# A change to a kernel

A Trainium2 kernel in Tile for eight cores. Each change is traced through the code before it is run; then its result is given, and at the end why.

## The inputs

From the reference program:

~~~python
kernel_name = 'mk_perceiver_d1_seqx_r2_f9faf3'
~~~

The reference program's inputs, by name, type and shape, before any split over the cores:

~~~text
x: bfloat16 [16, 64, 512]
ctx_1024: bfloat16 [16, 512, 512]
L0_xattn_Wq: bfloat16 [512, 1024]
L0_xattn_bq: bfloat16 [1024]
L0_xattn_Wk: bfloat16 [512, 1024]
L0_xattn_bk: bfloat16 [1024]
L0_xattn_Wv: bfloat16 [512, 1024]
L0_xattn_bv: bfloat16 [1024]
L0_xattn_Wo: bfloat16 [1024, 512]
L0_xattn_bo: bfloat16 [512]
L0_xattn_ln_gamma: bfloat16 [512]
L0_xattn_ln_beta: bfloat16 [512]
L0_attn_Wq: bfloat16 [512, 512]
L0_attn_bq: bfloat16 [512]
L0_attn_Wk: bfloat16 [512, 512]
L0_attn_bk: bfloat16 [512]
L0_attn_Wv: bfloat16 [512, 512]
L0_attn_bv: bfloat16 [512]
L0_attn_Wo: bfloat16 [512, 512]
L0_attn_bo: bfloat16 [512]
L0_ffn_W1: bfloat16 [8, 512, 2048]
L0_ffn_b1: bfloat16 [8, 2048]
L0_ffn_W2: bfloat16 [8, 2048, 512]
L0_ffn_b2: bfloat16 [8, 512]
L0_ffn_Wr: bfloat16 [512, 8]
L0_ffn_br: bfloat16 [8]
~~~

## The kernel

This version passes the check below. Parts that the changes do not touch are left out, as marked.

~~~python
import numpy as np
import concourse.bass as bass
import concourse.tile as tile
from concourse import mybir
from concourse.libnrt import (
    PhysicalAddress,
    get_dma_mask_from_physical,
    logical_to_physical_core_id,
)
BF = mybir.dt.bfloat16
F32 = mybir.dt.float32
I32 = mybir.dt.int32
# ... lines 13 to 25 left out
def _consts():
    import ml_dtypes
    ident = np.eye(128)
# ... lines 29 to 32 left out
    cb = np.concatenate([ident, tri, ones, iota, pair], axis=1).astype(ml_dtypes.bfloat16)
# ... lines 34 to 44 left out
    first = (np.arange(128) // 16 % 2 == 0).astype(float)
    half = np.stack([first * s, (1 - first) * s], axis=1)
    row = np.concatenate([128 * np.arange(1, 4), np.arange(1, 6)])
    cf = np.concatenate([rope, half, np.tile(row[None], (128, 1))], axis=1).astype(np.float32)
    return cb, cf
def _route(arm, targets):
    first = arm.logical - arm.logical % 8
# ... lines 52 to 68 left out
def kernel(tc, ins, outs):
# ... lines 70 to 72 left out
    cb_d = nc.inline_tensor(cb_np, name="cb_table")
# ... lines 74 to 78 left out
    with contextlib.ExitStack() as st:
        const = st.enter_context(tc.tile_pool(name="const", bufs=1))
        wpool = st.enter_context(tc.tile_pool(name="wpool", bufs=1))
        keep = st.enter_context(tc.tile_pool(name="keep", bufs=1))
        small = st.enter_context(tc.tile_pool(name="small", bufs=4))
# ... lines 84 to 86 left out
        wall = keep.tile([128, 4, 8], F32, name="wall")
        prt = keep.tile([128, 4, 512], BF, name="prt")
        fin = keep.tile([128, 8, 512], BF, name="fin")
        cb = const.tile([128, 514], BF, name="cb")
        cf = const.tile([128, 266], F32, name="cf")
        ident, tri, ones, iota = (cb[:, i * 128 : (i + 1) * 128] for i in range(4))
        pair2 = cb[:, 512:514]
        xin = keep.tile([128, 512], BF, name="xin")
# ... lines 95 to 108 left out
        cc = st.enter_context(
            tc.collective(replica_groups=groups, shared_outs=[xall[:], wall[:], prt[:], fin[:]], sems=6)
        )
        bpos = {}
        def bias_rows(eng, col, items):
            off = 0
            for nm, rows, ap in items:
                eng.dma_start(out=brow[off : off + rows, col, :], in_=ap)
                bpos[nm] = col * 128 + off
# ... lines 118 to 124 stand in the diff
            nc.scalar, 0,
            [(nm, 8, row_view(nm)) for nm in ("L0_xattn_bq", "L0_xattn_bk")],
        )
        nc.sync.dma_start(out=wk[:, :, 0:256], in_=wk_v[:, :, 0:256])
        nc.sync.dma_start(out=xin[:], in_=ins["x"].rearrange("b s d -> (b s) d"))
# ... lines 130 to 135 left out
        nc.sync.dma_start(out=cb[:, 128:514], in_=cb_d[:, 128:514])
# ... lines 137 to 141 left out
        aw = {}
        def load_aw(nm):
            t = wpool.tile([128, 4, 512], BF, name="a" + nm)
            nc.sync.dma_start(
                out=t[:], in_=ins["L0_attn_" + nm].rearrange("(k p) n -> p k n", p=128)
            )
            aw[nm] = t
        rowb = const.tile([128, 512], BF, name="rowb")
        nc.gpsimd.memset(rowb[:], 0.0)
        sel = const.tile([128, 4, 128], BF, name="sel")
        nc.gpsimd.memset(sel[:], 0.0)
        for i in range(4):
            nc.gpsimd.memset(sel[32 * i : 32 * i + 1, i, :], 1.0)
# ... lines 155 to 158 left out
        gb = const.tile([128, 2, 512], BF, name="gb")
# ... lines 160 to 182 left out
        b2_t = const.tile([8, 512], BF, name="b2_t")
        nc.sync.dma_start(out=b2_t[:], in_=ins["L0_ffn_b2"])
        wm = wpool.tile([128, 4, 8192], BF, name="wm")
# ... lines 186 to 194 left out
        def keep_warm(dst, n):
            for _ in range(n):
                nc.tensor.matmul(
                    dst, lhsT=zero[:, 0:128], rhs=zero[:], start=True, stop=True,
                    skip_group_check=True,
                )
        def ln_stats(chunks, between=None):
            stt = small.tile([128, 2, 6], F32, name="stt")
            for i, c in enumerate(chunks):
                nc.vector.bn_stats(out=stt[:, i, :], in_=c)
                if between is not None:
                    between(i)
            return ln_rstd(stt[:, 0 : len(chunks), :])
        def ln_rstd(stats):
            mv = small.tile([128, 2], F32, name="mv")
            nc.vector.bn_aggr(out=mv[:], in_=stats)
            lnv = small.tile([128, 1], F32, name="lnv")
            nc.scalar.activation(out=lnv[:], in_=mv[:, 1:2], func=ACT.Ln, bias=eps[:])
            rstd = small.tile([128, 1], F32, name="rstd")
            nc.scalar.activation(out=rstd[:], in_=lnv[:], func=ACT.Exp, scale=-0.5)
            return mv, rstd
        def normalize(dst, src, mv, rstd):
            nc.vector.tensor_scalar(
                out=dst, in0=src, scalar1=mv[:, 0:1], scalar2=rstd[:],
                op0=ALU.subtract, op1=ALU.mult,
            )
        x1 = keep.tile([128, 512], F32, name="x1")
        with (
            ph1,
            contextlib.ExitStack() as st1,
            tc.tile_pool(name="xa", bufs=1) as xa,
            tc.tile_pool(name="xw", bufs=3) as xw,
            tc.tile_pool(name="pp", bufs=3, space=bass.MemoryType.PSUM) as pp,
            tc.tile_pool(name="pt", bufs=3, space=bass.MemoryType.PSUM) as ptp,
            tc.tile_pool(name="ps", bufs=2, space=bass.MemoryType.PSUM) as psp,
        ):
            ctxT = xa.tile([128, 4, 1024], BF, name="ctxT")
            def ctx_transpose(r):
# ... lines 233 to 239 stand in the diff
            bt = const.tile([128, 256], F32, name="bt")
            bq8 = const.tile([128, 8], F32, name="bq8")
            xnT = xa.tile([128, 4, 128], BF, name="xnT")
            def bias_transpose(col):
                bt_ps = ptp.tile([128, 128], BF, name="bt_ps", tag="tr")
                nc.tensor.transpose(bt_ps[:], brow[:, col, :], ident)
                nc.vector.tensor_copy(out=bt[:, col * 128 : col * 128 + 128], in_=bt_ps[:])
            def x_transpose():
                tp = ptp.tile([128, 4, 128], BF, name="tp", tag="tr")
                for k in range(4):
                    nc.tensor.transpose(tp[:, k, :], xnb[:, k * 128 : (k + 1) * 128], ident)
                nc.vector.tensor_scalar_mul(out=xnT[:], in0=tp[:], scalar1=0.125)
            def q_proj(jj):
# ... lines 253 to 262 left out
                for h in range(2):
                    pr = slice(64 * h, 64 * h + 64)
                    nc.vector.tensor_tensor(
                        out=qbd[pr, jj * 4 : jj * 4 + 4, :, 64 * h : 64 * h + 64],
                        in0=qp[pr, :, :, :],
                        in1=bq8[pr, jj * 4 : jj * 4 + 4].unsqueeze(2).unsqueeze(3).to_broadcast([64, 4, 2, 64]),
                        op=ALU.add,
                    )
            PTs = {}
# ... lines 272 to 278 stand in the diff
                    nc.tensor.matmul(
                        kp[:],
                        lhsT=wk[:, k, j * 128 : (j + 1) * 128],
                        rhs=ctxT[:, k, b * 512 : (b + 1) * 512],
# ... lines 283 to 288 stand in the diff
                    out=kc[:], in_=kp[:], func=ACT.Identity, bias=bt[:, c0 : c0 + 1]
                )
                kcs[i] = kc
            def scores(i):
                b, j = divmod(i, 8)
                sp = psp.tile([128, 512], F32, name="sp", tag="s")
                nc.tensor.matmul(sp[:], lhsT=qbd[:, j, b, :], rhs=kcs.pop(i)[:], start=True, stop=True)
                nmax = small.tile([128, 1], F32, name="nmax")
# ... lines 297 to 299 left out
                P = xw.tile([128, 512], BF, name="P")
                rs = small.tile([128, 1], F32, name="rs")
# ... lines 302 to 304 left out
                ri = small.tile([128, 1], F32, name="ri")
# ... lines 306 to 308 left out
            def p_transpose(i):
                b, j = divmod(i, 8)
                P = Ps.pop(i)
                pt = ptp.tile([128, 4, 128], BF, name="ptt", tag="tr")
                for kt in range(4):
                    nc.tensor.transpose(pt[:, kt, :], P[:, kt * 128 : (kt + 1) * 128], ident)
# ... lines 315 to 319 left out
            def p_ctx(b, hf, c):
# ... lines 321 to 329 left out
                (nc.vector.tensor_copy if c % 2 else nc.scalar.copy)(
                    out=pcT[:, c, 4 * hf : 4 * hf + 4, :, b, :],
                    in_=pc[:].rearrange("p (j h q) -> p j h q", j=4, h=2),
                )
            oT = xa.tile([128, 8, 128], BF, name="oT")
# ... lines 335 to 350 stand in the diff
                    in0=op_[:],
                    in1=bt[:, c0 + 4 * jj : c0 + 4 * jj + 4].unsqueeze(2).to_broadcast([128, 4, 128]),
                    op=ALU.add,
                )
# ... lines 355 to 362 stand in the diff
            xn = xa.tile([128, 512], F32, name="xn")
            nc.gpsimd.tensor_scalar(
# ... lines 365 to 383 stand in the diff
            nc.gpsimd.tensor_add(out=x1[:], in0=xin[:], in1=gb[:, 1, :])
            res = xn
            halves = (slice(0, 256), slice(256, 512))
            o_proj(1)
            yps = [pp.tile([128, 256], F32, name="yp", tag="big") for _ in halves]
            for jj in range(2):
                for yp, cs in zip(yps, halves):
                    if jj == 0:
                        nc.tensor.matmul(
                            yp[:], lhsT=sel[:, 0, :], rhs=rowb[:, cs], start=True, stop=False,
                        )
                    for j in range(4 * jj, 4 * jj + 4):
# ... lines 396 to 419 stand in the diff
        ordered = {mybir.EngineType.PE, mybir.EngineType.DVE, mybir.EngineType.Activation}
        def send_to_die(*parts):
            for arm in tc.SwitchCoreId([mybir.EngineType.Pool]):
                me = arm.logical % 8
                tg = [4 * (me // 4) + t for t in range(4)]
                for src, dst, sem in parts:
                    cc.remote_dma_fused(
                        [
# ... lines 428 to 432 left out
                            for t, (rid, pnc, m) in enumerate(_route(arm, tg))
                        ]
                    )
        with (
            tc.tile_pool(name="sa", bufs=1) as sa,
            tc.tile_pool(name="qps", bufs=3, space=bass.MemoryType.PSUM) as qps,
            tc.tile_pool(name="sps", bufs=1, space=bass.MemoryType.PSUM) as sps,
            tc.tile_pool(name="tps", bufs=1, space=bass.MemoryType.PSUM) as tps,
            tc.manual_schedule(engines=ordered),
        ):
            S = sps.tile([128, 4, 512], F32, name="S2")
            qr = sa.tile([128, 2, 2, 128], BF, name="qr")
            qm = sa.tile([128, 2, 2, 2, 128], BF, name="qm")
            k2 = sa.tile([128, 2, 2, 128], BF, name="k2")
            vbd = sa.tile([128, 2, 8, 66], BF, name="vbd")
            bvb = sa.tile([128, 4, 128], BF, name="bvb")
            c0 = bpos["L0_attn_bv"]
            nc.gpsimd.tensor_copy(
                out=bvb[:], in_=bt[:, c0 : c0 + 4].unsqueeze(2).to_broadcast([128, 4, 128])
            )
            nc.gpsimd.memset(vbd[:], 0.0)
            nc.gpsimd.tensor_copy(
# ... lines 455 to 460 stand in the diff
            nc.gpsimd.tensor_copy(out=wr32[:], in_=wr[:])
            nc.gpsimd.tensor_sub(
                out=db1[:], in0=bt[:, cb1 + 16 : cb1 + 32], in1=bt[:, cb1 : cb1 + 16]
            )
            nc.gpsimd.memset(kk[:, 0:1], 0.0)
            nc.gpsimd.memset(kk[:, 1:2], 1.0)
            mv, rstd = ln_stats([x1[:]])
            xnb = sa.tile([128, 512], BF, name="xnb2")
            normalize(xnb[:], x1[:], mv, rstd)
            rc_ps = qps.tile([128, 2, 8], F32, name="rc_ps", tag="q")
# ... lines 471 to 473 left out
            keep_warm(S[:, 0, :], 8)
            rc = sa.tile([128, 2, 8], F32, name="rc")
            nc.scalar.mul(out=rc[:, 0, :], in_=rc_ps[:, 0, :], mul=-1.0)
            nc.scalar.copy(out=rc[:, 1, :], in_=rc_ps[:, 1, :])
            xnT = sa.tile([128, 4, 192], BF, name="xnT2")
            tp = tps.tile([128, 4, 128], BF, name="tp2", tag="t")
            for k in range(4):
                nc.tensor.transpose(tp[:, k, :], xnb[:, k * 128 : (k + 1) * 128], ident)
            nc.vector.tensor_copy(out=xnT[:, :, 0:128], in_=tp[:])
            nc.scalar.copy(out=xnT[:, :, 128:192], in_=tp[:, :, 0:64])
            qk = {}
            for i, nm in ((2, "Wq"), (3, "Wk")):
                ps = qps.tile([128, 2, 2, 128], F32, name="qk_ps", tag="q")
                for par in range(2):
                    for jj in range(2):
                        cols = bass.ds(256 * jj + par, 128, 2)
                        nc.tensor.matmul(
                            ps[:, par, jj, :], lhsT=rowb[:, cols], rhs=sel[:, i, :], start=True, stop=False
                        )
                        for k in range(4):
                            nc.tensor.matmul(
                                ps[:, par, jj, :],
                                lhsT=aw[nm][:, k, cols],
                                rhs=xnT[:, k, 0:128],
# ... lines 498 to 510 stand in the diff
                        op=ALU.mult,
                    )
                if nm == "Wk":
                    nc.vector.tensor_scalar_mul(
                        out=qm[:, 0, :, :, :], in0=qr[:], scalar1=cf[:, 256:257]
                    )
                dst = qr if nm == "Wq" else k2
                for par in range(2):
                    nc.vector.tensor_add(
                        out=dst[:, par, :, :].rearrange("p j t -> p (j t)"),
# ... lines 521 to 527 stand in the diff
                for k in range(4):
                    nc.tensor.matmul(
                        vp[:],
                        lhsT=xnT[:, k, 64 * sw : 64 * sw + 128],
                        rhs=aw["Wv"][:, k, :],
# ... lines 533 to 536 left out
                for h in range(2):
                    pr = slice(64 * h, 64 * h + 64)
                    nc.scalar.copy(
                        out=vbd[pr, (h + sw) % 2, :, 32 * h : 32 * h + 32], in_=vv[pr, :, h, :]
                    )
            for hs in range(2):
                for jj in range(2):
                    for par in range(2):
                        for b in range(2):
                            bs = slice(64 * b, 64 * b + 64)
                            for r in range(4):
                                pr = slice(32 * r, 32 * r + 32)
                                c0 = (2 * jj + hs) * 64
                                nc.tensor.matmul(
                                    S[bs, r, c0 : c0 + 64],
                                    lhsT=qm[pr, hs, par, jj, bs],
                                    rhs=k2[pr, par, jj, bs],
                                    start=par == 0,
# ... lines 555 to 561 stand in the diff
            ET = sa.tile([128, 8, 128], BF, name="ET")
            zr = sa.tile([128, 8, 2], F32, name="zr")
            On = sa.tile([128, 8, 2, 32], BF, name="On")
            cT = sa.tile([128, 4, 128], BF, name="cT")
            for jj in range(2):
                Sj = S[:, :, 128 * jj : 128 * jj + 128].rearrange("p r (h n) -> p r h n", h=2)
                nc.vector.tensor_reduce(out=mx[:, jj, :, :], in_=Sj, axis=AX.X, op=ALU.max)
                nc.vector.tensor_tensor(
# ... lines 570 to 572 left out
                    op=ALU.subtract,
# ... lines 574 to 579 left out
            tp8 = tps.tile([128, 8, 128], BF, name="tp3", tag="t")
            ops = {}
            def e_transpose(jj):
                tp = tp8[:, 4 * jj : 4 * jj + 4, :]
                for r in range(4):
                    nc.tensor.transpose(tp[:, r, :], E[:, 4 * jj + r, :], ident)
                (nc.scalar.copy if jj else nc.vector.tensor_copy)(
                    out=ET[:, 4 * jj : 4 * jj + 4, :], in_=tp
                )
            def av(jj):
                ops = qps.tile([128, 4, 66], F32, name="ops", tag="q")
                for r in range(4):
                    for b in range(2):
                        bs = slice(64 * b, 64 * b + 64)
                        nc.tensor.matmul(
                            ops[bs, r, :], lhsT=ET[:, 4 * jj + r, bs], rhs=vbd[:, b, 4 * jj + r, :],
                            start=True, stop=True,
                        )
                rs4 = slice(4 * jj, 4 * jj + 4)
                nc.vector.reciprocal(out=zr[:, rs4, :], in_=ops[:, :, 64:66])
                nc.vector.tensor_tensor(
                    out=On[:, rs4, :, :].rearrange("p r h d -> p (r h) d"),
                    in0=ops[:, :, 0:64].rearrange("p r (h d) -> p r h d", h=2),
                    in1=zr[:, rs4, :].unsqueeze(3).to_broadcast([128, 4, 2, 32]),
                    op=ALU.mult,
                )
            def o_transpose(jj):
                tp = tps.tile([128, 2, 128], BF, name="tpo", tag="t")
                for i in range(2):
                    nc.tensor.transpose(
                        tp[:, i, :],
                        On[:, 4 * jj + 2 * i : 4 * jj + 2 * i + 2, :, :].rearrange("p r h d -> p (r h d)"),
                        ident,
                    )
# ... lines 614 to 665 stand in the diff
                out=lg[:], in0=lt[:], scalar=rstd[:], in1=rc[:, 1, :], op0=ALU.mult, op1=ALU.add
            )
            nm = small.tile([128, 1], F32, name="nm")
            nc.vector.tensor_reduce(out=nm[:], in_=lg[:], axis=AX.X, op=ALU.max, negate=True)
            ex = small.tile([128, 8], F32, name="ex")
            nc.scalar.activation(out=ex[:], in_=lg[:], func=ACT.Exp, bias=nm[:])
            nc.scalar.preload_act_table_set("gelu_and_others")
            t8 = small.tile([128, 8], F32, name="t8")
            nc.vector.max(out=t8[:], in_=lg[:])
            we = small.tile([128, 8], F32, name="we")
            wsum = small.tile([128, 1], F32, name="wsum")
            nc.vector.scalar_tensor_tensor(
                out=we[:], in0=lg[:], scalar=t8[:, 1:2], in1=ex[:],
                op0=ALU.is_ge, op1=ALU.mult, accum_out=wsum[:],
            )
            wrc = small.tile([128, 1], F32, name="wrc")
# ... lines 682 to 695 stand in the diff
        with (
            tc.tile_pool(name="fm", bufs=1) as fm,
            tc.tile_pool(name="fw", bufs=3) as fw,
            tc.tile_pool(name="acc", bufs=1, space=bass.MemoryType.PSUM) as accp,
            tc.tile_pool(name="gp", bufs=1, space=bass.MemoryType.PSUM) as gp,
# ... lines 701 to 711 stand in the diff
            pp_ = gp.tile([128, 5, 2], F32, name="pp_", tag="g")
            nc.tensor.matmul(pp_[:], lhsT=tri, rhs=m[:, 4:9, :], start=True, stop=False)
            for d in range(1, 5):
                nc.tensor.matmul(
                    pp_[:], lhsT=ones, rhs=m[:, 4 - d : 9 - d, :], start=False, stop=d == 4
                )
            mb = fm.tile([128, 4, 2], F32, name="mb")
            nc.vector.tensor_scalar(
                out=mb[:], in0=m[:, 4:8, :], scalar1=-BIG, scalar2=BIG, op0=ALU.mult, op1=ALU.add
            )
            posb = fm.tile([128, 2, 4], BF, name="posb")
            nc.vector.tensor_tensor(
                out=posb[:].rearrange("p e s -> p s e"), in0=pp_[:, 0:4, :], in1=mb[:], op=ALU.add
            )
            cnt = fm.tile([128, 2], F32, name="cnt")
            acc = [accp.tile([128, 512], F32, name=f"acc{s}") for s in range(4)]
            def one_hot(posk, wk):
                P = fw.tile([128, 4, 128], BF, name="Pg")
                Pw = fw.tile([128, 4, 128], BF, name="Pw")
# ... lines 731 to 738 left out
                nc.gpsimd.tensor_tensor(
                    out=Pw[:], in0=P[:], in1=wk.unsqueeze(2).to_broadcast(shp), op=ALU.mult,
                )
                return P, Pw
            def gather(P, Pw):
                xsel = fw.tile([128, 4, 128], BF, name="xsel")
                g = [
                    gp.tile([128, 2, 128], F32, name="gx", tag="g"),
                    hpp.tile([128, 2, 128], F32, name="gx2", tag="hp_"),
                ]
                for s2 in range(2):
                    for d2 in range(2):
                        for s in (2 * s2, 2 * s2 + 1):
                            for i in range(2):
                                dt = 2 * d2 + i
                                nc.tensor.matmul(
                                    g[d2][:, i, :], lhsT=xall[:, s, dt * 128 : (dt + 1) * 128],
                                    rhs=P[:, s, :], start=s == 0 and i == 0, stop=s == 3,
                                    skip_group_check=True,
                                )
                nc.vector.tensor_copy(out=xsel[:, 0:2, :], in_=g[0][:])
                nc.scalar.copy(out=xsel[:, 2:4, :], in_=g[1][:])
                ct_ps = gp.tile([128, 4, 128], BF, name="ct_ps", tag="g")
                for s in range(4):
                    nc.tensor.transpose(ct_ps[:, s, :], Pw[:, s, :], ident)
# ... lines 764 to 770 stand in the diff
                    hp_ = hpp.tile([128, 4, 128], F32, name="hp_", tag="hp_")
                    for i in range(4):
                        ht = 4 * h4 + i
                        for k in range(4):
                            nc.tensor.matmul(
                                hp_[:, i, :], lhsT=w1f(k, ht), rhs=xsel[:, k, :],
                                start=k == 0, stop=k == 3,
                            )
# ... lines 779 to 792 stand in the diff
                        skip_group_check=True,
                    )
            def own_expert(e):
# ... lines 796 to 802 stand in the diff
            hcnt = fm.tile([128, 2], F32, name="hcnt")
            dpos = fm.tile([128, 4], F32, name="dpos")
            dw = fm.tile([128, 4], F32, name="dw")
            it2 = fm.tile([128, 5], F32, name="it2")
            nit = fm.tile([128, 2], F32, name="nit")
            nii = fm.tile([128, 1], I32, name="nii")
            def overflow_setup():
                nc.vector.tensor_tensor(
                    out=ov[:],
                    in0=cnt[:].unsqueeze(2).to_broadcast([128, 2, 3]),
                    in1=cf[:, 258:261].unsqueeze(1).to_broadcast([128, 2, 3]),
                    op=ALU.is_gt,
                )
                nc.vector.tensor_reduce(out=hcnt[:], in_=ov[:], axis=AX.X, op=ALU.add)
                nc.vector.tensor_sub(out=dpos[:], in0=pos[:, 1, :], in1=pos[:, 0, :])
                nc.vector.tensor_sub(out=dw[:], in0=wown[:, :, 1], in1=wown[:, :, 0])
            def overflow_count():
                nc.vector.tensor_add(out=nit[:, 0:1], in0=hcnt[:, 0:1], in1=hcnt[:, 1:2])
                nc.vector.tensor_scalar(
                    out=it2[:], in0=cf[:, 261:266], scalar1=nit[:, 0:1], scalar2=None, op0=ALU.is_lt
                )
                nc.vector.tensor_reduce(out=nit[:, 1:2], in_=it2[:], axis=AX.X, op=ALU.add)
                nc.vector.tensor_copy(out=nii[:], in_=nit[:, 1:2])
            def piece_params(kt):
                ek = fw.tile([128, 1], F32, name="ek")
# ... lines 828 to 830 left out
                eki = fw.tile([128, 1], I32, name="eki")
                nc.vector.tensor_copy(out=eki[:], in_=ek[:])
                er = nc.values_load(
                    eki[0:1, 0:1], engines=[mybir.EngineType.PE], min_val=0, max_val=1,
                    skip_runtime_bounds_check_because="the result of a comparison",
                )
                noff = fw.tile([128, 1], F32, name="noff")
                nc.vector.scalar_tensor_tensor(
                    out=noff[:], in0=ek[:], scalar=hcnt[:, 0:1], in1=kt, op0=ALU.mult, op1=ALU.subtract
                )
                nc.vector.tensor_scalar(
                    out=noff[:], in0=noff[:], scalar1=128.0, scalar2=-128.0, op0=ALU.mult, op1=ALU.add
                )
                posf = fw.tile([128, 4], F32, name="posf")
                posk = fw.tile([128, 4], BF, name="posk")
                wk_ = fw.tile([128, 4], F32, name="wk_")
                nc.vector.scalar_tensor_tensor(
                    out=posf[:], in0=dpos[:], scalar=ek[:], in1=pos[:, 0, :], op0=ALU.mult, op1=ALU.add
                )
                nc.vector.tensor_scalar_add(out=posk[:], in0=posf[:], scalar1=noff[:])
                nc.vector.scalar_tensor_tensor(
                    out=wk_[:], in0=dw[:], scalar=ek[:], in1=wown[:, :, 0], op0=ALU.mult, op1=ALU.add
                )
                P, Pw = one_hot(posk[:], wk_[:])
                b1k = fw.tile([128, 16], F32, name="b1k")
                nc.vector.scalar_tensor_tensor(
                    out=b1k[:], in0=db1[:], scalar=ek[:], in1=bt[:, cb1 : cb1 + 16],
                    op0=ALU.mult, op1=ALU.add,
                )
                def w(which, a, b):
# ... lines 861 to 867 stand in the diff
            g0 = gather(*one_hot(posb[:, 0, :], wown[:, :, 0]))
            pos = fm.tile([128, 2, 4], F32, name="pos")
            nc.vector.tensor_tensor(
                out=pos[:].rearrange("p e s -> p s e"), in0=pp_[:, 0:4, :], in1=mb[:], op=ALU.add
# ... lines 872 to 875 left out
            P, Pw, ex2 = piece_params(kk[:, 0:1])
            overflow_count()
            nit_v = nc.values_load(
                nii[0:1, 0:1], min_val=0, max_val=5,
# ... lines 880 to 888 stand in the diff
                ffn(*g3, ex3, False)
                nc.vector.tensor_scalar_add(out=kk[:, 1:2], in0=kk[:, 1:2], scalar1=1.0)
            for cs in halves:
                for s in range(4):
                    (nc.vector.tensor_copy if s % 2 else nc.scalar.copy)(
                        out=ps_[:, s, cs], in_=acc[s][:, cs]
                    )
        send_to_die(
            (lambda t: ps_[:, t, halves[0]], lambda q: prt[:, q, halves[0]], 2),
            (lambda t: ps_[:, t, halves[1]], lambda q: prt[:, q, halves[1]], 3),
        )
        fo = late.tile([128, 512], BF, name="fo")
# ... lines 901 to 914 stand in the diff
                    first = arm.logical - me
                    ph = logical_to_physical_core_id(first, arm.node_id_4 & 1, trn_type="TRN2")
                    pa = PhysicalAddress.from_phys(ph)
                    full = get_dma_mask_from_physical(arm.pa.phys, ph)
                    mk = sum(1 << e for e in [e for e in range(16) if full >> e & 1][:8])
                    cc.remote_dma_fused(
                        [
                            bass.RemoteDMATransfer(
                                dma_engine_mask=mk,
                                srcs=[fo[:, cs]],
                                dsts=[
                                    bass.Dst(
                                        fin[:, me, cs], rid=pa.rid, pnc=pa.pnc,
# ... lines 928 to 933 left out
                    if me == 0:
                        cc.wait_inc(cc.sems[4 + i], 64, acquire=[fin[:, :, cs]])
                        store.dma_start(
                            out=out.rearrange("(r b) s d -> (b s) r d", b=2)[:, :, cs],
                            in_=fin[:, :, cs],
                        )
~~~

## The check

Each version is built for the chip and then run in the instruction-level simulator with its race detector on. The run must end, and the outputs must be finite and agree with the reference within bounds. A version can fail by a data race, a semaphore race, a deadlock, NaN or inf, wrong values, a read of memory that it has not written, or a refusal by the build. The simulator fills memory that was never written with NaN and refuses most reads of bytes that still belong to an earlier tile. Tile gives a tile its slot at its first write; tiles of one tag take their slots in the order in which the code first writes them, while other ready work may be reordered; a deadlock over slots is found when the kernel is built.

## Change 1, to the kernel above

~~~diff
--- before.py
+++ after.py
@@ -118,7 +118,8 @@
                 off += rows
         def row_view(nm):
             return ins[nm].rearrange("(r f) -> r f", f=128)
-        nc.sync.dma_start(out=cb[:, 0:128], in_=cb_d[:, 0:128])
+        base = nc.vector.snap((nc.vector.partition_id() % 4) * 2, min_val=0, max_val=6)
+        nc.scalar.dma_start(out=cb[:, 0:128], in_=cb_d[:, 0:128])
         nc.sync.dma_start(out=ctxn[:, 0:2, :], in_=ctx_v[:, 0:2, :])
         nc.scalar.dma_start(out=ctxn[:, 2:4, :], in_=ctx_v[:, 2:4, :])
         bias_rows(
@@ -233,7 +234,7 @@
                 tp = ptp.tile([128, 4, 128], BF, name="tp", tag="tr")
                 for k in range(4):
                     nc.tensor.transpose(tp[:, k, :], ctxn[:, r, k * 128 : (k + 1) * 128], ident)
-                copy = (nc.vector.tensor_copy, nc.scalar.copy)[r % 2]
+                copy = nc.scalar.copy if r in (2, 5, 7) else nc.vector.tensor_copy
                 copy(out=ctxT[:, :, r * 128 : (r + 1) * 128], in_=tp[:])
             st1.enter_context(tc.manual_schedule(engines={mybir.EngineType.PE}))
             keep_warm(pp.tile([128, 512], F32, name="warm_ps", tag="big")[:], 6)
@@ -272,7 +273,7 @@
             pcT = xa.tile([128, 4, 8, 2, 2, 64], BF, name="pcT")
             kcs = {}
             Ps = {}
-            def k_proj(i):
+            def k_proj(i, between=None):
                 b, j = divmod(i, 8)
                 kp = pp.tile([128, 512], F32, name="kp", tag="big")
                 for k in range(4):
@@ -283,6 +284,8 @@
                         start=k == 0,
                         stop=k == 3,
                     )
+                if between is not None:
+                    between()
                 kc = xw.tile([128, 512], BF, name="kc", bufs=4)
                 c0 = bpos["L0_xattn_bk"] + j
                 nc.scalar.activation(
@@ -335,16 +338,17 @@
             def o_proj(jj):
                 c0 = bpos["L0_xattn_bv"]
                 op_ = pp.tile([128, 4, 128], F32, name="op_", tag="big")
-                for j in range(4):
-                    for c in range(4):
+                for c in range(4):
+                    for j in range(4):
                         for h in range(2):
                             n0 = (4 * jj + j) * 128 + 64 * h
                             nc.tensor.matmul(
                                 op_[64 * h : 64 * h + 64, j, :],
                                 lhsT=wv[:, c, n0 : n0 + 64],
                                 rhs=pcT[:, c, 4 * jj + j, h, :, :],
-                                start=c == 0,
+                                start=c == 0 and j == 0,
                                 stop=c == 3,
+                                skip_group_check=True,
                             )
                 nc.vector.tensor_tensor(
                     out=oT[:, 4 * jj : 4 * jj + 4, :],
@@ -355,8 +359,6 @@
             K, S, T, C, Q, PC = k_proj, scores, p_transpose, ctx_transpose, q_proj, p_ctx
             for r in range(4):
                 C(r)
-            bias_transpose(0)
-            nc.vector.tensor_scalar_mul(bq8[:], bt[:, 0:8], 0.125)
             mv, rstd = ln_stats([xin[:]])
             xnb = xa.tile([128, 512], BF, name="xnb")
             normalize(xnb[:], xin[:], mv, rstd)
@@ -365,19 +367,20 @@
                 out=xn[:], in0=xin[:], scalar1=mv[:, 0:1], scalar2=rstd[:],
                 op0=ALU.subtract, op1=ALU.mult,
             )
-            K(0), K(1), K(2), x_transpose(), Q(0), K(3), S(0), K(4), S(1), C(4), Q(1)
+            K(0, lambda: bias_transpose(0))
+            nc.vector.tensor_scalar_mul(bq8[:], bt[:, 0:8], 0.125)
+            K(1), x_transpose(), K(2), Q(0), K(3), K(4), S(0), S(1), C(4), Q(1)
             K(5), S(2), C(5), S(3), T(0), K(6), S(4), C(6), T(1)
             K(7), S(5), C(7), T(2), bias_transpose(1), S(6), T(3)
             K(8), PC(0, 0, 0), S(7), T(4)
             K(9), PC(0, 0, 1), S(8), T(5)
             K(10), PC(0, 0, 2), S(9), T(6)
             K(11), PC(0, 0, 3), S(10), T(7), T(8)
-            K(12), PC(0, 1, 0), S(11), T(9)
-            K(13), PC(0, 1, 1), S(12), T(10)
-            K(14), PC(0, 1, 2), S(13), T(11)
-            K(15), PC(0, 1, 3), S(14), T(12)
-            PC(1, 0, 0), S(15), T(13)
-            PC(1, 0, 1), T(14), PC(1, 0, 2), PC(1, 0, 3), T(15)
+            K(12), S(11), T(9), K(13), S(12), T(10), K(14), S(13), T(11)
+            K(15), S(14), T(12), PC(0, 1, 0), S(15), T(13), PC(0, 1, 1), T(14)
+            PC(0, 1, 2), PC(0, 1, 3), T(15)
+            for c in range(4):
+                PC(1, 0, c)
             o_proj(0)
             for c in range(4):
                 PC(1, 1, c)
@@ -396,24 +399,28 @@
                         nc.tensor.matmul(
                             yp[:], lhsT=oT[:, j, :], rhs=wo[:, j, cs], start=False, stop=j == 7,
                         )
-            for yp, cs in zip(yps, halves):
-                nc.vector.tensor_add(out=res[:, cs], in0=xn[:, cs], in1=yp[:])
             keep_warm(psp.tile([128, 512], F32, name="warm_ps", tag="s")[:], 8)
-            mv, rstd = ln_stats([res[:, 0:256], res[:, 256:512]])
-            nc.vector.scalar_tensor_tensor(
-                out=res[:], in0=res[:], scalar=mv[:, 0:1], in1=gb[:, 0, :],
-                op0=ALU.subtract, op1=ALU.mult,
-            )
-            nc.vector.scalar_tensor_tensor(
-                out=x1[:], in0=res[:], scalar=rstd[:], in1=x1[:], op0=ALU.mult, op1=ALU.add
-            )
+            with tc.manual_schedule(engines={mybir.EngineType.DVE}):
+                stt = small.tile([128, 2, 6], F32, name="stt")
+                for i, (yp, cs) in enumerate(zip(yps, halves)):
+                    nc.vector.tensor_add(out=res[:, cs], in0=xn[:, cs], in1=yp[:])
+                    nc.vector.bn_stats(out=stt[:, i, :], in_=res[:, cs])
+                mv, rstd = ln_rstd(stt[:])
+                nc.vector.scalar_tensor_tensor(
+                    out=res[:], in0=res[:], scalar=mv[:, 0:1], in1=gb[:, 0, :],
+                    op0=ALU.subtract, op1=ALU.mult,
+                )
+                nc.vector.scalar_tensor_tensor(
+                    out=x1[:], in0=res[:], scalar=rstd[:], in1=x1[:], op0=ALU.mult, op1=ALU.add
+                )
         late = st.enter_context(tc.tile_pool(name="late", bufs=1))
-        x2h = keep.tile([128, 512], BF, name="x2h")
-        x2l = keep.tile([128, 512], BF, name="x2l")
         xs = xin
         wsm = keep.tile([128, 8], F32, name="wsm")
         x2 = late.tile([128, 512], F32, name="x2")
         wT = late.tile([8, 128], BF, name="wT")
+        wsb = late.tile([128, 8], BF, name="wsb")
+        m = late.tile([128, 9, 2], BF, name="m")
+        nc.gpsimd.memset(m[:], 0.0)
         db1 = late.tile([128, 16], F32, name="db1")
         kk = late.tile([128, 2], F32, name="kk")
         cb1 = bpos["b1"]
@@ -455,6 +462,8 @@
                 out=vbd[:, :, :, 64:66].rearrange("p b h c -> p (b h) c"),
                 in_=pair2.unsqueeze(1).to_broadcast([128, 16, 2]),
             )
+            cfb = sa.tile([128, 256], BF, name="cfb")
+            nc.gpsimd.tensor_copy(out=cfb[:], in_=cf[:, 0:256])
             id32 = sa.tile([128, 128], F32, name="id32")
             nc.gpsimd.tensor_copy(out=id32[:], in_=ident)
             wr32 = sa.tile([128, 4, 8], F32, name="wr32")
@@ -498,13 +507,18 @@
                                 start=False,
                                 stop=k == 3,
                             )
+                raw = sa.tile([128, 2, 4, 64], BF, name=f"raw_{i}")
+                nc.scalar.copy(
+                    out=raw[:].rearrange("p a b n -> p (a b n)"),
+                    in_=ps[:].rearrange("p a b n -> p (a b n)"),
+                )
                 t0 = sa.tile([128, 2, 4, 64], BF, name=f"t0_{i}")
                 t1 = sa.tile([128, 2, 4, 64], BF, name=f"t1_{i}")
                 for t, c in ((t0, 0), (t1, 128)):
                     nc.vector.tensor_tensor(
                         out=t[:],
-                        in0=ps[:].rearrange("p par j (b n) -> p par (j b) n", b=2),
-                        in1=cf[:, c : c + 128]
+                        in0=raw[:],
+                        in1=cfb[:, c : c + 128]
                         .rearrange("p (par n) -> p par n", par=2)
                         .unsqueeze(2)
                         .to_broadcast([128, 2, 4, 64]),
@@ -521,7 +535,7 @@
                         in0=t0[:, par, :, :].rearrange("p j t -> p (j t)"),
                         in1=t1[:, 1 - par, :, :].rearrange("p j t -> p (j t)"),
                     )
-                if nm == "Wq":
+                if nm == "Wk":
                     nc.scalar.mul(out=qm[:, 1, :, :, :], in_=qr[:], mul=cf[:, 257:258])
             for sw in range(2):
                 vp = qps.tile([128, 512], F32, name="v2p", tag="q")
@@ -555,7 +569,14 @@
                                     stop=par == 1,
                                     tile_position=(32 * r, 64 * b),
                                 )
-            keep_warm(qps.tile([128, 512], F32, name="warm_q", tag="q")[:], 5)
+            yps = [qps.tile([128, 256], F32, name="yp2", tag="q") for _ in halves]
+            for yp, cs in zip(yps, halves):
+                nc.tensor.matmul(yp[:], lhsT=sel[:, 1, :], rhs=rowb[:, cs], start=True, stop=False)
+                for j in range(4):
+                    nc.tensor.matmul(
+                        yp[:], lhsT=bvb[:, j, :], rhs=aw["Wo"][:, j, cs], start=False, stop=False
+                    )
+            keep_warm(qps.tile([128, 512], F32, name="warm_q", tag="q")[:], 2)
             mx = sa.tile([128, 2, 4, 2], F32, name="mx")
             Pf = sa.tile([128, 2, 4, 2, 64], F32, name="Pf")
             E = sa.tile([128, 8, 128], BF, name="E")
@@ -614,52 +635,44 @@
                 (nc.vector.tensor_copy if jj else nc.scalar.copy)(
                     out=cT[:, 2 * jj : 2 * jj + 2, :], in_=tp[:]
                 )
-            def wo_const(i):
-                nc.tensor.matmul(
-                    S[:, i, 0:256], lhsT=sel[:, 1, :], rhs=rowb[:, halves[i]], start=True, stop=False
-                )
-                for j in range(4):
-                    nc.tensor.matmul(
-                        S[:, i, 0:256], lhsT=bvb[:, j, :], rhs=aw["Wo"][:, j, halves[i]],
-                        start=False, stop=False,
-                    )
             def wo_part(i, js):
                 for j in js:
                     nc.tensor.matmul(
-                        S[:, i, 0:256], lhsT=cT[:, j, :], rhs=aw["Wo"][:, j, halves[i]],
+                        yps[i][:], lhsT=cT[:, j, :], rhs=aw["Wo"][:, j, halves[i]],
                         start=False, stop=j == 3,
                     )
-            e_transpose(0), wo_const(0), av(0), e_transpose(1), wo_const(1), av(1)
+            e_transpose(0), av(0), e_transpose(1), av(1)
             o_transpose(0), wo_part(0, (0, 1)), o_transpose(1), wo_part(1, (0, 1))
             wo_part(0, (2, 3)), wo_part(1, (2, 3))
             x2T = sa.tile([128, 4, 128], F32, name="x2T")
-            lp = qps.tile([128, 8], F32, name="lp", tag="q")
+            xts = [
+                tps.tile([128, 2, 128], F32, name="xt0", tag="t"),
+                qps.tile([128, 2, 128], F32, name="xt1", tag="q"),
+            ]
+            lp = S[:, 0, 0:8]
             stt = small.tile([128, 2, 6], F32, name="stt")
             for i, cs in enumerate(halves):
-                nc.vector.tensor_add(out=x2[:, cs], in0=S[:, i, 0:256], in1=x1[:, cs])
+                nc.vector.tensor_add(out=x2[:, cs], in0=yps[i][:], in1=x1[:, cs])
             for i, cs in enumerate(halves):
-                for k in (2 * i, 2 * i + 1):
+                for k in range(2):
                     nc.tensor.transpose(
-                        S[:, 2 + i, (k % 2) * 128 : (k % 2) * 128 + 128],
-                        x2[:, k * 128 : (k + 1) * 128], id32[:],
+                        xts[i][:, k, :], x2[:, (2 * i + k) * 128 : (2 * i + k + 1) * 128], id32[:]
                     )
                 nc.vector.bn_stats(out=stt[:, i, :], in_=x2[:, cs])
-                nc.scalar.copy(
-                    out=x2T[:, 2 * i : 2 * i + 2, :].rearrange("p k t -> p (k t)"),
-                    in_=S[:, 2 + i, 0:256],
-                )
+            nc.scalar.copy(out=x2T[:, 0:2, :], in_=xts[0][:])
+            mv, rstd = ln_rstd(stt[:])
+            nc.vector.tensor_copy(out=x2T[:, 2:4, :], in_=xts[1][:])
             for k in range(4):
                 nc.tensor.matmul(
-                    lp[:], lhsT=x2T[:, k, :], rhs=wr32[:, k, :], start=k == 0, stop=k == 3,
-                )
-            mv, rstd = ln_rstd(stt[:])
+                    lp, lhsT=x2T[:, k, :], rhs=wr32[:, k, :], start=k == 0, stop=k == 3,
+                )
             x2c = sa.tile([128, 512], F32, name="x2c")
             nc.vector.tensor_scalar_sub(out=x2c[:], in0=x2[:], scalar1=mv[:, 0:1])
             nc.scalar.mul(out=xs[:], in_=x2c[:], mul=rstd[:])
             send_to_die((lambda t: xs[:], lambda q: xall[:, q, :], 0))
             lt = small.tile([128, 8], F32, name="lt")
             nc.vector.scalar_tensor_tensor(
-                out=lt[:], in0=rc[:, 0, :], scalar=mv[:, 0:1], in1=lp[:], op0=ALU.mult, op1=ALU.add
+                out=lt[:], in0=rc[:, 0, :], scalar=mv[:, 0:1], in1=lp, op0=ALU.mult, op1=ALU.add
             )
             lg = small.tile([128, 8], F32, name="lg")
             nc.vector.scalar_tensor_tensor(
@@ -682,14 +695,7 @@
             nc.vector.reciprocal(out=wrc[:], in_=wsum[:])
             nc.vector.tensor_scalar_mul(out=wsm[:], in0=we[:], scalar1=wrc[:])
             send_to_die((lambda t: wsm[:], lambda q: wall[:, q, :], 1))
-            keep_warm(S[:, 0, :], 10)
-            wsb = sa.tile([128, 8], BF, name="wsb")
-            nc.vector.tensor_copy(out=wsb[:], in_=wsm[:])
-            wt_ps = tps.tile([8, 128], BF, name="wt_ps", tag="t")
-            nc.tensor.transpose(wt_ps[:], wsb[:], ident)
-            nc.scalar.copy(out=wT[:], in_=wt_ps[:])
-            nc.scalar.copy(out=x2h[:], in_=x2[:])
-            nc.gpsimd.tensor_sub(out=x2l[:], in0=x2[:], in1=x2h[:])
+            keep_warm(S[:, 3, :], 16)
         cc.wait_inc(cc.sems[1], 16, acquire=[wall[:]])
         cc.wait_inc(cc.sems[0], 16, acquire=[xall[:]])
         ps_ = late.tile([128, 4, 512], BF, name="ps_")
@@ -701,11 +707,7 @@
             tc.tile_pool(name="hp", bufs=2, space=bass.MemoryType.PSUM) as hpp,
             tc.tile_pool(name="yp", bufs=1, space=bass.MemoryType.PSUM) as ypp,
         ):
-            pid = nc.vector.partition_id()
-            base = nc.vector.snap((pid % 4) * 2, min_val=0, max_val=6)
             wv_own = wall[:, :, bass.ds(base, 2)]
-            m = fm.tile([128, 9, 2], BF, name="m")
-            nc.vector.memset(m[:], 0.0)
             nc.vector.tensor_single_scalar(out=m[:, 4:8, :], in_=wv_own, scalar=0.0, op=ALU.is_gt)
             wown = fm.tile([128, 4, 2], F32, name="wown")
             nc.vector.tensor_copy(out=wown[:], in_=wv_own)
@@ -764,7 +766,7 @@
                 ct = fw.tile([128, 4, 128], BF, name="ct")
                 nc.vector.tensor_copy(out=ct[:], in_=ct_ps[:])
                 return xsel, ct
-            def ffn(xsel, ct, expert, first):
+            def ffn(xsel, ct, expert, first, split=False):
                 w1f, w2f, b1f = expert
                 hT = fw.tile([128, 16, 128], BF, name="hT")
                 for h4 in range(4):
@@ -779,14 +781,30 @@
                         nc.scalar.activation(
                             out=hT[:, ht, :], in_=hp_[:, i, :], func=ACT.Gelu, bias=b1f(ht)
                         )
-                y = ypp.tile([128, 512], F32, name="y", tag="y")
+                yb = fw.tile([128, 512], BF, name="yb")
+                if split:
+                    ys = [
+                        ypp.tile([128, 256], F32, name="y0", tag="y"),
+                        gp.tile([128, 256], F32, name="y1", tag="g"),
+                    ]
+                else:
+                    y = ypp.tile([128, 512], F32, name="y", tag="y")
                 for ht in range(16):
-                    nc.tensor.matmul(
-                        y[:], lhsT=hT[:, ht, :], rhs=w2f(ht), start=ht == 0, stop=ht == 15
-                    )
-                yb = fw.tile([128, 512], BF, name="yb")
-                nc.vector.tensor_copy(out=yb[:, 0:256], in_=y[:, 0:256])
-                nc.scalar.copy(out=yb[:, 256:512], in_=y[:, 256:512])
+                    if split:
+                        for y, lo in zip(ys, (0, 256)):
+                            nc.tensor.matmul(
+                                y[:], lhsT=hT[:, ht, :], rhs=w2f(ht, lo, lo + 256),
+                                start=ht == 0, stop=ht == 15,
+                            )
+                    else:
+                        nc.tensor.matmul(
+                            y[:], lhsT=hT[:, ht, :], rhs=w2f(ht, 0, 512), start=ht == 0, stop=ht == 15
+                        )
+                if split:
+                    nc.vector.tensor_copy(out=yb[:, 0:256], in_=ys[0][:])
+                    nc.scalar.copy(out=yb[:, 256:512], in_=ys[1][:])
+                else:
+                    nc.vector.tensor_copy(out=yb[:], in_=y[:])
                 for s in range(4):
                     nc.tensor.matmul(
                         acc[s][:], lhsT=ct[:, s, :], rhs=yb[:], start=first, stop=True,
@@ -796,7 +814,7 @@
                 c0 = bpos["b1"] + 16 * e
                 return (
                     lambda k, ht: wm[:, e, k * 2048 + ht * 128 : k * 2048 + ht * 128 + 128],
-                    lambda ht: wm[:, 2 + e, ht * 512 : ht * 512 + 512],
+                    lambda ht, lo, hi: wm[:, 2 + e, ht * 512 + lo : ht * 512 + hi],
                     lambda ht: bt[:, c0 + ht : c0 + ht + 1],
                 )
             ov = fm.tile([128, 2, 3], F32, name="ov")
@@ -861,7 +879,7 @@
                     return wm[:, bass.ds(er + 2 * which, 1), a:b].rearrange("p a b -> p (a b)")
                 expert = (
                     lambda k, ht: w(0, k * 2048 + ht * 128, k * 2048 + ht * 128 + 128),
-                    lambda ht: w(1, ht * 512, ht * 512 + 512),
+                    lambda ht, lo, hi: w(1, ht * 512 + lo, ht * 512 + hi),
                     lambda ht: b1k[:, ht : ht + 1],
                 )
                 return P, Pw, expert
@@ -880,9 +898,16 @@
                 skip_runtime_bounds_check_because="a sum of five comparisons",
             )
             ffn(*g0, own_expert(0), True)
+            nc.vector.tensor_copy(out=wsb[:], in_=wsm[:])
+            wt_ps = gp.tile([8, 128], BF, name="wt_ps", tag="g")
+            nc.tensor.transpose(wt_ps[:], wsb[:], ident)
+            nc.vector.tensor_copy(out=wT[:], in_=wt_ps[:])
+            wb_ps = gp.tile([128, 512], F32, name="wb_ps", tag="g")
+            nc.tensor.matmul(wb_ps[:], lhsT=wT[:], rhs=b2_t[:], start=True, stop=True)
+            nc.vector.tensor_add(out=x2[:], in0=x2[:], in1=wb_ps[:])
             g2 = gather(P, Pw)
             ffn(*g1, own_expert(1), False)
-            ffn(*g2, ex2, False)
+            ffn(*g2, ex2, False, True)
             with tc.For_i(0, nit_v, 1):
                 P, Pw, ex3 = piece_params(kk[:, 1:2])
                 g3 = gather(P, Pw)
@@ -901,14 +926,10 @@
         with tc.tile_pool(name="fs", bufs=1, space=bass.MemoryType.PSUM) as fsp:
             fs = [fsp.tile([128, 256], F32, name=f"fs{i}") for i in range(2)]
             for i, cs in enumerate(halves):
-                nc.tensor.matmul(fs[i][:], lhsT=ident, rhs=x2h[:, cs], start=True, stop=False)
-                nc.tensor.matmul(fs[i][:], lhsT=ident, rhs=x2l[:, cs], start=False, stop=False)
-                nc.tensor.matmul(fs[i][:], lhsT=wT[:], rhs=b2_t[:, cs], start=False, stop=False)
-            for i, cs in enumerate(halves):
                 cc.wait_inc(cc.sems[2 + i], 16, acquire=[prt[:, :, cs]])
                 for s in range(4):
-                    nc.tensor.matmul(fs[i][:], lhsT=ident, rhs=prt[:, s, cs], start=False, stop=s == 3)
-                (nc.vector.tensor_copy if i else nc.scalar.copy)(out=fo[:, cs], in_=fs[i][:])
+                    nc.tensor.matmul(fs[i][:], lhsT=ident, rhs=prt[:, s, cs], start=s == 0, stop=s == 3)
+                nc.vector.tensor_add(out=fo[:, cs], in0=fs[i][:], in1=x2[:, cs])
                 store = nc.sync
                 for arm in tc.SwitchCoreId([mybir.EngineType.Pool, mybir.EngineType.SP]):
                     me = arm.logical % 8
~~~

### Trace

1. Hunks in order.
- `base` is snapped at the kernel's start; the `cb[:, 0:128]` load moves to the scalar queue.
- Context-transpose copies: ScalarE for r = 2, 5, 7.
- `k_proj` gains `between`.
- `o_proj` swaps the c and j loops, with `start=c == 0 and j == 0`.
- `bias_transpose(0)` moves inside `K(0)`; K, S, T and PC are reordered (tags big, tr, s; `kc` with 4 buffers).
- First LN: a DVE `manual_schedule`, add and `bn_stats` alternating.
- `x2h`, `x2l` go; `wsb`, `m` move to `late`.
- `cfb`, `raw_2`, `raw_3` are new in `sa`; `qm[:, 1]` is written in the Wk trip.
- `yps` takes two `q` slots; `xt0` takes tag t, `xt1` tag q; `lp` lies in `S[:, 0, 0:8]`; `keep_warm` uses `S[:, 3, :]`.
- `ffn` gains `split`, with `y1` in tag g; `wt_ps`, `wb_ps` take tag g; `x2` absorbs b2; `fs` starts at s == 0.

2. Is `base` sound so far from its use? The snap precedes `wall[:, :, bass.ds(base, 2)]`, is on the same engine, and gives 0, 2, 4 or 6, so the slice ends at 8 at most, the width of `wall`. The intervening `SwitchCoreId` names Pool only. The other queue for `cb` changes no dependency: `ident` is still written before `C(0)` in the trace.

3. Does one start per `op_` suffice? The tile is 4*128*4 = 2048 bytes, one bank. Trip c=0, j=0, h=0 writes partitions 0-63 with start; h=1 writes 64-127 with start. The PSUM page of the Trainium skill says a start clears the bank's bits over the quadrants written, so h=1 leaves quadrants 0 and 1 alone. At c=0, j=1 there is no start and the columns' bits are clear: overwrite. Trip c=2, j=2 adds; trip c=3, j=3, h=1 adds and stops. In the new loop order no second start falls inside an open group, so the sums are right.

4. Is `bt` written before `kc` 0 reads it? `bias_rows` puts bq in rows 0-7 and bk in 8-15 of column 0. In `K(0)` the call `between()` is traced after the matmuls and before the activation that reads `bt[:, 8:9]`, and `bias_transpose(0)` writes `bt[:, 0:128]`. `bq8` follows, and `Q(0)` comes two K calls later. `bt_ps` is the fifth tr tile of three slots; it waits for a `C` copy, which needs nothing from PE later on. `xnb` is normalized before `x_transpose`. Every operand has its writer.

5. Can `kc` with 4 buffers stall? K0 to K3 fill four. `K(4)` now precedes `S(0)`, so its activation needs the slot that `S(0)` frees. On PE the K4 matmuls need only a big slot, freed by an earlier activation; then `S(0)` needs `kc` 0 and `qbd`, neither of which depends on `kc` 4. ACT is not under manual order here, and its `kc` 4 instruction can be placed after `S(0)`. K5 reuses the slot of `kc` 1, released by `S(1)`, already issued. From K12 on, each K is matched by one S: at K12 the live ones are 11 and 12; at K15, 14 and 15. No cycle.

6. Does delaying `PC(0, 1, c)` starve the transposed P? Now T12, T13 and T14 precede `PC(0, 1, 3)`. The storage of `PTs` is in the lines left out. If there were eight per-step buffers, or two per-group ones, T12 to T14 would park in the three `tr` slots, and PE would go on to `PC(0, 1, 2)` and `PC(0, 1, 3)` before T15 asks for a fourth. That ends. A smaller count could block T14, but no printed line shows one. P itself: after S15 and before T13 the live ones are 13, 14, 15, three of three.

7. Is `pcT` complete for `o_proj(0)`? It reads heads 0-3 for both b; `PC(0, 0, c)` and all four `PC(1, 0, c)` are ahead of it. `PC(1, 1, c)` comes after T15 and before `o_proj(1)`. Complete.

8. The DVE block: `add` 0, `bn_stats` 0, `add` 1, `bn_stats` 1, `bn_aggr`, then the two `scalar_tensor_tensor`. ACT's Ln and Exp wait only on `bn_aggr`; the last DVE op waits on Exp and on Pool's x1. Each has an earlier producer. The context is nested inside the PE one; the Trainium skill does not say whether that is accepted, so a builder objection remains a small residue.

9. Rope. `raw` flattens 2*2*128 = 512 into 2*4*64 = 512, the same order as the old `par (j b) n` view. ACT reads PSUM and writes bf16 SBUF, which is legal. `cfb` comes from the 256 rope columns of `cf`, written on Pool earlier. `qr` is finished in the Wq trip, so both halves of `qm` in the Wk trip read final data, before the score loops. bf16 tables cost rounding only.

10. `q` slots, three banks. `yp2` 0 and 1 hold two until the `x2` adds; the third passes through `warm_q`, `ops` 0, `ops` 1, `xt1`. `ops` 1 on PE waits for the DVE reciprocal and multiply of `ops` 0, which need only `av(0)`'s matmuls. `xt1` waits for `av(1)`'s DVE ops, which precede the `x2` adds. Tag t: tp2, tp3, tpo, tpo, xt0, each read before the next. PE then reaches `lp` after both x2T copies; ACT runs copy, Ln, Exp, and DVE runs `bn_aggr` before its copy. No engine's order runs against another's.

11. Do the open `yp2` groups lose bits? Each is a padded bank of its own; `warm_q` with start clears only its bank. `bvb`, `rowb`, `sel` and Wo are written earlier. `lp` starts in bank 0 after the softmax has read the scores; `keep_warm` at bank 3 spares it. `lt` reads one PSUM input, `lp`.

12. Expert phase: 4 + 1 + 2 + 1 = 8 banks. Tag g after gather 1: `wt_ps`, `wb_ps`, `gx`, `ct_ps`, `y1`, then the loop. Each is released by a DVE or ACT read that needs nothing later. `wT` [8,128] by `b2_t` [8,512] gives [128,512], and the add takes one PSUM input. `x2`'s other readers are earlier.

13. Split: ht=0 reads columns 0-255 and 256-511, ht=7 begins at 3584, ht=15 ends at 8192, the edge of `wm`. Both lambdas take (ht, lo, hi), and every call passes three.

14. Tail: `fs` opens at s=0, closes at s=3, and `fo` = fs + x2, equal to the removed ident, low-part and b2 terms. `m` is zeroed by Pool in full before DVE writes 4:8. Space: `keep` loses 2 KiB, `sa` gains about 2.5 KiB; small.

15. Weighing: no fault was found. The riskiest access is the single-slot rotation of tag q under ordered engines, closed by `ops` being consumed by DVE inside `av`. Residues are the unseen `PTs` buffers and the nested manual context. The forecast is a pass; a deadlock would be the next likeliest.

Verdict before the run: it passes the check (chance of passing: 79 in 100).

### Result

The version passed the check.

## Why change 1 passed

A near version read memory that it had not written, or went out of bounds:

~~~text
concourse.bass_interp.WorkerFailure: Worker process crashed during simulation: 1 (exit code 1), 2 (exit code 1), 3 (exit code 1), 4 (exit code 1), 5 (exit code 1), 6 (exit code 1), 7 (exit code 1), 8 (exit code 1)
Worker 1 raised RuntimeError: Attempt to read data for sbuf tensor bt_214 (id: 33) accessed memory that's uninitialized
(The other workers' errors are in this exception's `raised`, and on stderr.)
~~~

From that version to this one:

~~~diff
--- before.py
+++ after.py
@@ -274,5 +274,5 @@
             kcs = {}
             Ps = {}
-            def k_proj(i):
+            def k_proj(i, between=None):
                 b, j = divmod(i, 8)
                 kp = pp.tile([128, 512], F32, name="kp", tag="big")
@@ -285,4 +285,6 @@
                         stop=k == 3,
                     )
+                if between is not None:
+                    between()
                 kc = xw.tile([128, 512], BF, name="kc", bufs=4)
                 c0 = bpos["L0_xattn_bk"] + j
@@ -366,5 +368,5 @@
                 op0=ALU.subtract, op1=ALU.mult,
             )
-            K(0), bias_transpose(0)
+            K(0, lambda: bias_transpose(0))
             nc.vector.tensor_scalar_mul(bq8[:], bt[:, 0:8], 0.125)
             K(1), x_transpose(), K(2), Q(0), K(3), K(4), S(0), S(1), C(4), Q(1)
~~~

The place that the near version broke is the first key projection. Its activation passes `bias=bt[:, c0 : c0 + 1]` with `c0 = bpos["L0_xattn_bk"] + j`. `bias_rows` puts eight bq rows and then the bk rows in column 0, so `K(0)` reads `bt` column 8. The first write of those bytes is the copy in `bias_transpose(0)`.

The old code called `bias_transpose(0)` before any K. The new code moves it in among the projections, and two lines keep the order right: `K(0, lambda: bias_transpose(0))`, and `between()` ahead of the activation in `k_proj`. The copy into `bt[:, 0:128]` is thus traced first, and the read depends on it.

The near version had `K(0), bias_transpose(0)`. There the activation was traced before any write of `bt`, so no dependency could make it wait for the later copy. Its message reports a read of `bt_214` as uninitialized. It does not name the reading instruction, but the code does: in the near version this activation is the only read of `bt` traced before that copy, and the differing lines move only this write relative to this read. The `bq8` read follows the copy in both versions.

The deciding rule comes from the code and the stated way Tile tracks dependencies, by recorded accesses in program order; the message supplies the symptom.

The trace in hindsight. The forecast was right. Step 4 decided it: it finds the writer of `bt[:, 8:9]` before its first reader. Step 15 ranks tag q as riskiest instead; the near run shows the `bt` order was a fragile place.

False words:
- Step 1, "First LN": the block under the DVE `manual_schedule` normalizes `res` after the output projection; `ln_stats([xin[:]])` comes before it.
- Step 7, "heads 0-3": `o_proj(0)` covers j = 0 to 3 with two h each, eight heads.
- Step 8, "wait only on `bn_aggr`": Ln also reads `eps`, and Exp reads Ln's `lnv`.
- Step 12, "`x2`'s other readers are earlier": the final `nc.vector.tensor_add(out=fo[:, cs]` reads it later, as step 14 says.

Step 6 rested on a guess at the left-out `PTs` storage. The result settles that no slot deadlock arises there and that the build accepts the nested `manual_schedule`; chip behaviour was not run.

To carry over. When a change moves a setup step in among its consumers, find the first traced read of its output, inside helper calls too, and check that the write is traced before it.
